# A change to a kernel

A Trainium2 kernel in raw Bass. Each change is traced through the code before it is run; then its result is given, and at the end why.

## The inputs

From the reference program:

~~~python
kernel_name = 'mk_hybrid_d1_jaxref_r8_58bbe9'
~~~

The reference program's inputs, by name, type and shape:

~~~text
L0_attn_a_x: float32 [16, 256, 128]
L0_attn_a_wq: float32 [16, 64, 128]
L0_attn_a_wk: float32 [16, 64, 128]
L0_attn_a_wv: float32 [16, 64, 128]
L0_attn_a_wo: float32 [128, 1024]
L0_attn_b_Wq: float32 [128, 128]
L0_attn_b_Wk: float32 [128, 128]
L0_attn_b_Wv: float32 [128, 128]
L0_attn_b_Wo: float32 [128, 128]
L0_attn_b_bo: float32 [128]
L0_ffn_slot_init: float32 [64, 128]
L0_ffn_w1: float32 [256, 64]
L0_ffn_b1: float32 [64]
L0_ffn_w2: float32 [64, 64]
L0_ffn_b2: float32 [64]
L0_ffn_tau: float32 [1]
L0_ffn_Wih: float32 [384, 128]
L0_ffn_Whh: float32 [384, 128]
L0_ffn_bih: float32 [384]
L0_ffn_bhh: float32 [384]
L0_ffn_wq: float32 [128, 32]
L0_ffn_bq: float32 [32]
L0_ffn_wk: float32 [128, 32]
L0_ffn_bk: float32 [32]
L0_ffn_wv: float32 [128, 128]
L0_ffn_bv: float32 [128]
L0_ffn_ln_g: float32 [128]
L0_ffn_ln_b: float32 [128]
L0_ffn_wvp: float32 [128, 128]
L0_ffn_bvp: float32 [128]
L0_ffn_wo: float32 [128, 128]
L0_ffn_bo: float32 [128]
~~~

## The kernel

This version passes the check below. Parts that the changes do not touch are left out, as marked.

~~~python
import concourse.bass as bass
from concourse import mybir
from contextlib import ExitStack
import numpy as np
F32 = mybir.dt.float32
F16 = mybir.dt.float16
BF16 = mybir.dt.bfloat16
ACT = mybir.ActivationFunctionType
ALU = mybir.AluOpType
X_AXIS = mybir.AxisListType.X
NB, SEQ, D = 16, 256, 128
NT = NB * SEQ // 128
QT = SEQ // 128
H = 16
EA = 64
EB = D // H
GA = H // 4
NS, TOPK, DQ, DH = 64, 8, D // 4, D // 2
EPS = 1e-5
V_UP = 32.0
CHUNKS = 2
CB = NB // CHUNKS
CT = CB * QT
PAIRS = CB // 2
MASKED = -1e30
TAKEN = -3e38
W = EA + 1
ROLLS = H // 2
class Chain:
    def __init__(self, eng, sem):
        self.eng, self.sem, self.count, self.looped = eng, sem, 0, 0
    def link(self, ins):
        self.count += 1
        ins.then_inc(self.sem, 1)
        self.eng.wait_ge(self.sem, self.looped + self.count)
    def enter(self, trip, per):
        self.looped, self.before, self.per = trip * per, self.count, per
    def leave(self, trips):
        assert self.count - self.before == self.per, (self.count - self.before, self.per)
        self.looped, self.count = 0, self.before + trips * self.per
def a_steps(first=False, last=False):
    steps = []
    for g in range(GA):
        prepare = not (last and g == GA - 1)
        begun = not (first and g == 0)
        def put(cond, *new):
            steps.extend((kind, g, n) for kind, n in new if cond)
# ... lines 48 to 69 left out
def b_steps(par, former=True, before=True, ahead=True, ahead2=True):
    one, two = ahead, ahead2
    steps = []
    def put(cond, *names):
        if cond:
            steps.extend((n[0], par, n[1]) if isinstance(n, tuple) else (n, par, 0) for n in names)
    put(True, "soft")
    put(two, "norm")
    put(one, "v", ("roll", 0), ("roll", 1))
    put(before, "yt")
    put(former, ("gather", 1), "normal")
    put(two, "apply")
# ... lines 82 to 85 left out
    put(True, "sumexp")
    put(one, ("roll", 4), ("dots", 0), ("roll", 5))
    put(before, "add")
    put(one, ("roll", 6), ("flip", 0))
    put(two, "xt")
    put(one, ("roll", 7), ("dots", 1))
    put(True, ("gather", 0))
    put(two, "qk")
    put(one, ("flip", 1))
    return steps
A_PROLOGUE = [("norm", 3, 0), ("apply", 3, 0), ("xt", 3, 0), ("qk", 3, 0), ("qk", 3, 1), ("lo", 3, 0),
              ("lo", 3, 1), ("masks", 3, 0), ("max", 3, 0), ("v", 3, 0), ("vlo", 3, 0), ("masks", 3, 1), ("max", 3, 1)]
A_EPILOGUE = [("turn", 0, 0), ("pv", 0, 0), ("pv", 0, 1), ("normal", 0, 0), ("turn", 1, 0), ("project", 1, 0)]
B_PROLOGUE = [("norm", 0, 0), ("apply", 0, 0), ("xt", 0, 0), ("qk", 0, 0), ("v", 1, 0)]
for m in range(ROLLS):
    B_PROLOGUE += [("roll", 1, m)] + ([("dots", 1, m // 4)] if m % 4 == 3 else [])
B_PROLOGUE += [("flip", 1, 0), ("flip", 1, 1), ("norm", 1, 0), ("apply", 1, 0), ("xt", 1, 0), ("qk", 1, 0)]
B_EPILOGUE = [("yt", 0, 0), ("project", 0, 0), ("gather", 0, 1), ("normal", 0, 0), ("ffn_stats", 0, 0), ("add", 0, 0),
              ("ffn_apply", 0, 0), ("yt", 1, 0), ("project", 1, 0), ("add", 1, 0)]
R_STEPS = ("qk", "v", "turn", "project", "xt", "yt")
def fills_of(steps):
    return [s for s in steps if s[0] in R_STEPS]
A_PLAN = [(A_PROLOGUE, -1, None), (a_steps(first=True), 0, None), (a_steps(), 1, NB - 2),
          (a_steps(last=True), NB - 1, None), (A_EPILOGUE, NB, None)]
B_PLAN = [(B_PROLOGUE, -1, None), (b_steps(0, former=False, before=False) + b_steps(1, before=False), 0, None),
# ... lines 111 to 113 left out
F_PLAN = [("stats", 1), ("hidden", 0), ("apply", 1), ("logits", 0), ("hidden", 1),
          ("logits", 1), ("top", 0), ("alpha", 0), ("read", 0), ("top", 1), ("slots", 0), ("inputs", 0), ("alpha", 1),
          ("read", 1), ("gates", 0), ("slots", 1), ("inputs", 1)]
LATER = ["gates", "candidate", "new", "qkv", "scores", "probs", "attend", "ynorm", "values", "out"]
# ... lines 118 to 120 left out
class Fill:
    def __init__(self, number, looped, former):
        self.bank, self.count, self.former = number % 2, number + 1 + looped, former
def run_plan(eng, plan, do, chain=None, per=0):
    number, history = 0, []
    for steps, index, trips in plan:
        mine = fills_of(steps)
        if trips:
            assert len(mine) % 2 == 0 and [f[0] for f in history[-2:]] == mine[-2:]
            with eng.Fori(0, trips) as i:
                if chain:
                    chain.enter(i, per)
                past, k = [(f, index - 1 + i) for f in mine[-2:]], 0
                for step in steps:
                    fill = None
                    if step[0] in R_STEPS:
                        fill = Fill(number + k, i * len(mine), past[-2])
                        past.append((step, index + i))
                        k += 1
                    do(step, index + i, fill)
            if chain:
                chain.leave(trips)
            history += [(f, index + trips - 1) for f in mine]
            number += trips * len(mine)
        else:
            for step in steps:
                fill = None
                if step[0] in R_STEPS:
                    fill = Fill(number, 0, history[-2] if len(history) >= 2 else None)
                    history.append((step, index))
                    number += 1
                do(step, index, fill)
PACK_NAMES = {
# ... lines 154 to 160 left out
def build(nc, x_in, w_in, shapes, scratch, out):
    ctx = ExitStack()
    with ctx:
        def sb(name, shape, dt=F32, stage=ctx):
            return stage.enter_context(nc.sbuf_tensor(name, shape, dt))
        def sem(name):
            return ctx.enter_context(nc.semaphore(name))
# ... lines 168 to 177 left out
                    **dict(zip("ab", shape[1:-1])))
                column += size
        ident, identb = w["ident"], w["identb"]
        ones = sb("ones", [128, 128])
        a_wqk_h, a_wqk_l = sb("a_wqk_h", [128, 8, 2, 128], F16), sb("a_wqk_l", [128, 8, 2, 128], F16)
        a_wv_h, a_wv_l = sb("a_wv_h", [128, H * EA], F16), sb("a_wv_l", [128, H * EA], F16)
        b_w_h, b_w_l = sb("b_w_h", [128, 3, 128], F16), sb("b_w_l", [128, 3, 128], F16)
# ... lines 185 to 192 left out
        X = sb("X", [128, NT, D])
        stats, mv = sb("stats", [128, NT, 6]), sb("mv", [128, NT, 2])
        veps, rstd = sb("veps", [128, NT]), sb("rstd", [128, NT])
        zeros, minus_m, shift = sb("zeros", [128, QT]), sb("minus_m", [128, QT]), sb("shift", [128, QT])
# ... lines 197 to 203 left out
        with ExitStack() as in_f:
# ... lines 205 to 208 left out
            CHUNK_BUFFERS = {
# ... lines 210 to 230 left out
        b_qt = sb("b_qt", [128, 2, SEQ])
        b_kh, b_kl = sb("b_kh", [128, 2, SEQ], F16), sb("b_kl", [128, 2, SEQ], F16)
        b_prod = sb("b_prod", [128, ROLLS, 2, SEQ])
        b_st = sb("b_st", [128, 2, 2 * SEQ])
        b_v = sb("b_v", [128, 2, QT, EB, 2 * H])
        b_e = sb("b_e", [128, 2, QT, H, H])
        b_m, b_rs = sb("b_m", [128, QT, H]), sb("b_rs", [128, 2, QT, H])
        b_w8 = sb("b_w8", [128, QT, H, EB, H])
        b_s = sb("b_s", [128, 2, QT, H * EB])
        b_o = sb("b_o", [128, QT, H, EB])
        b_y, b_yt = sb("b_y", [128, 2, QT, D]), sb("b_yt", [128, SEQ])
        banks = ctx.enter_context(nc.psum_tensor("PS", [128, 8, 512], F32))
        PS = [banks[:, i, :] for i in range(8)]
        R, T, M, O = PS[0:2], PS[2:4], PS[4:6], PS[6:8]
        TT, MM, OO = banks[:, 2:4, :], banks[:, 4:6, :], banks[:, 6:8, :]
# ... lines 246 to 250 left out
        set_mm, set_ev, consts_set = sem("set_mm"), sem("set_ev"), sem("consts_set")
        def mm3(pe, dst, ah, al, bh, bl, start, stop):
            pe.matmul(dst, ah, bh, start=start, stop=False, skip_group_check=True)
            pe.matmul(dst, ah, bl, start=False, stop=False, skip_group_check=True)
            return pe.matmul(dst, al, bh, start=False, stop=stop, skip_group_check=True)
        def wait(eng, semaphore, value):
            if not (isinstance(value, int) and value <= 0):
                eng.wait_ge(semaphore, value)
        def one_tile(t):
            return slice(t, t + 1) if isinstance(t, int) else bass.ds(t, 1)
        def norm_stats(dve, link, X, tile, n, o=0):
            for t in range(n):
                ins = dve.bn_stats(stats[:, o + t, :], X[:, one_tile(tile + t), :].rearrange("p a d -> p (a d)"))
            link(ins)
            dve.memset(gate[:, :], 0.0)
            for t in range(n):
                ins = dve.bn_aggr(mv[:, o + t, :], stats[:, o + t, :])
            return ins
        def norm_rstd(pool, link, n, o=0):
            link(pool.tensor_tensor(veps[:, o:o + n], mv[:, o:o + n, 1], eps[:, 0:n], ALU.add))
            return pool.tensor_tensor(rstd[:, o:o + n], veps[:, o:o + n], minus_half[:, 0:n], ALU.pow)
        def norm_apply(dve, X, tile, n, dst, o=0):
            for t in range(n):
                ins = dve.tensor_scalar(dst[:, t, 0:D], X[:, one_tile(tile + t), :].rearrange("p a d -> p (a d)"),
                                        mv[:, o + t, 0:1], rstd[:, o + t:o + t + 1], ALU.subtract, ALU.mult)
            return ins
# ... lines 277 to 281 left out
        def early_norm(dve, link, kind, rep):
            k = rep * CHUNKS + 1
            if kind == "ffn_stats":
                norm_stats(dve, link, X, 0, CT, CT).then_inc(f["stats"], 1)
            else:
                dve.wait_ge(f["rstd"], k)
                norm_apply(dve, X, 0, CT, f_xs[0], CT).then_inc(f["normed"], 1)
        def early_rstd(pool, link, rep):
            pool.wait_ge(f["stats"], rep * CHUNKS + 1)
            norm_rstd(pool, link, CT, CT).then_inc(f["rstd"], 1)
# ... lines 292 to 298 left out
        def a_read(step, b):
            kind, g, j = step
            u = GA * b + g
            return {"qk": (a_lo, 2 * (u + 1) + j + 1), "v": (a_values, u + 2),
                    "turn": (a_turned, u - 1), "project": (a_added, b), "xt": (a_xl, b + 2)}[kind]
        def half(par):
            return slice(64 * par, 64 * par + 64)
# ... lines 306 to 415 left out
            def do(step, b, fill):
                kind, g, j = step
                u = GA * b + g
                me, nx = g % 2, (g + 1) % 2
                if kind in ("xt", "qk", "v", "turn"):
                    act.wait_ge(a_filled, fill.count)
                    src = R[fill.bank]
                if kind == "xt":
                    act.activation(xh[:, :], src[:, 0:SEQ], ACT.Copy).then_inc(a_xh, 1)
                elif kind == "qk":
                    act.activation(a_qk_h[:, nx, j, :, :].rearrange("p z t -> p (z t)"), src[:, :],
                                   ACT.Copy).then_inc(a_hi, 1)
                elif kind == "v":
                    act.activation(a_vh[:, (g + 1) % GA, :, :, 0:EA], src[:, :].rearrange("p (t h e) -> p t h e", t=QT, h=4),
                                   ACT.Copy).then_inc(a_vhi, 1)
                elif kind == "exps":
                    act.wait_ge(a_exp_mm, 2 * u + j + 1)
                    act.activation((a_p0, a_p1)[j][:, me, :, :, :].rearrange("p a h q -> p a (h q)"),
                                   TT[:, :, 0:512 - 256 * j], ACT.Exp, scale=EA ** -0.5)
                elif kind == "exph":
                    act.activation((a_ph0, a_ph1)[j][:, me, :, :, :].rearrange("p a h q -> p a (h q)"),
                                   TT[:, :, 0:512 - 256 * j], ACT.Exp, scale=EA ** -0.5).then_inc(a_exped, 1)
                elif kind == "turn":
                    c = 2 * ((g - 2) % GA)
                    act.activation(a_ot[:, c:c + 2, :], src[:, :].rearrange("p (c t) -> p c t", c=2),
                                   ACT.Copy).then_inc(a_turned, 1)
            run_plan(act, A_PLAN, do)
        def a_vector(dve, chain):
            link, split = chain.link, {}
            def do(step, b, fill):
                kind, g, j = step
                u = GA * b + g
                me, nx = g % 2, (g + 1) % 2
                if kind in ("ffn_stats", "ffn_apply"):
                    early_norm(dve, link, kind, 0)
                elif kind == "norm":
                    if isinstance(b, int) and b == 0:
                        dve.wait_ge(x_late, 16)
                    norm_stats(dve, link, X, (b + 1) * QT, QT).then_inc(a_stats, 1)
                elif kind == "apply":
                    dve.wait_ge(a_rstd, b + 2)
                    norm_apply(dve, X, (b + 1) * QT, QT, xn).then_inc(a_normed, 1)
                elif kind == "xt":
                    dve.wait_ge(a_xh, b + 2)
                    dve.tensor_tensor(xl[:, :], R[fill.bank][:, 0:SEQ], xh[:, :], ALU.subtract).then_inc(a_xl, 1)
                elif kind == "qk":
                    split[j] = fill.bank
                elif kind == "lo":
                    dve.wait_ge(a_hi, 2 * (u + 1) + j + 1)
                    dve.tensor_tensor(a_qk_l[:, nx, j, :, :].rearrange("p z t -> p (z t)"), R[split[j]][:, :],
                                      a_qk_h[:, nx, j, :, :].rearrange("p z t -> p (z t)"),
                                      ALU.subtract).then_inc(a_lo, 1)
                elif kind == "v":
                    split[2] = fill.bank
                elif kind == "vlo":
                    dve.wait_ge(a_vhi, u + 2)
                    dve.tensor_tensor(a_vl[:, (g + 1) % GA, :, :, :], R[split[2]][:, :].rearrange("p (t h e) -> p t h e", t=QT, h=4),
                                      a_vh[:, (g + 1) % GA, :, :, 0:EA], ALU.subtract).then_inc(a_values, 1)
                elif kind == "max":
                    dve.wait_ge(a_max_mm, 2 * (u + 1) + j + 1)
                    dve.tensor_reduce(a_nm[:, nx, j, :].rearrange("p (a h) -> p a h", a=2)[:, :, 0:2],
                                      MM[:, :, 0:256 * (j + 1)].rearrange("p a (h k) -> p a h k", h=2),
                                      X_AXIS, ALU.max, negate=True).then_inc(a_maxed, 1)
                elif kind == "maxrow":
                    dve.wait_ge(a_row_mm, u + 1)
                    dve.tensor_copy(a_nmt[:, me, :], a_row[:, 0:SEQ]).then_inc(a_maxrow, 1)
                elif kind == "normal":
                    dve.wait_ge(a_pv, 2 * u)
                    o = OO[:, :, 0:4 * W].rearrange("p q (h e) -> p q h e", h=4)
                    link(dve.reciprocal(a_rs[:, :, :], o[:, :, :, EA:EA + 1].rearrange("p q h a -> p q (h a)")))
                    dve.tensor_tensor(a_o[:, nx, :, :, :], o[:, :, :, 0:EA],
                                      a_rs[:, :, :].unsqueeze(3).to_broadcast([128, QT, 4, EA]),
                                      ALU.mult).then_inc(a_normal, 1)
                elif kind == "project":
                    dve.wait_ge(a_filled, fill.count)
                    xb = X[:, bass.ds((b - 1) * QT, QT), :]
                    dve.tensor_tensor(xb, R[fill.bank][:, 0:SEQ].rearrange("p (t d) -> p t d", t=QT), xb,
                                      ALU.add).then_inc(a_added, 1)
            run_plan(dve, A_PLAN, do, chain, 1 + GA)
            dve.wait_ge(a_added, NB)
        def a_gpsimd(pool, chain):
            def do(step, b, fill):
                kind, g, j = step
                u = GA * b + g
                if kind == "ffn_stats":
                    early_rstd(pool, chain.link, 0)
                elif kind == "norm":
                    pool.wait_ge(a_stats, b + 2)
                    norm_rstd(pool, chain.link, QT).then_inc(a_rstd, 1)
                elif kind == "exph":
                    pool.wait_ge(a_exped, 2 * u + j + 1)
                    p, ph, pl = ((a_p0, a_ph0, a_pl0), (a_p1, a_ph1, a_pl1))[j]
                    pool.tensor_tensor(*(n[:, g % 2, :, :, :].rearrange("p a h q -> p (a h q)") for n in (pl, p, ph)),
                                       ALU.subtract).then_inc(a_split, 1)
            run_plan(pool, A_PLAN, do, chain, 1)
        b_filled = sem("b_filled")
        b_stats, b_rstd, b_normed = sem("b_stats"), sem("b_rstd"), sem("b_normed")
        b_xh, b_xl, b_hi, b_lo, b_values = sem("b_xh"), sem("b_xl"), sem("b_hi"), sem("b_lo"), sem("b_values")
        b_rolled, b_multiplied, b_dotted = sem("b_rolled"), sem("b_multiplied"), sem("b_dotted")
        b_shifted, b_exped, b_weighed, b_normal = sem("b_shifted"), sem("b_exped"), sem("b_weighed"), sem("b_normal")
        b_raised, b_flipped = sem("b_raised"), sem("b_flipped")
        b_gathered, b_summed, b_divided = sem("b_gathered"), sem("b_summed"), sem("b_divided")
        b_stored, b_loaded, b_turned, b_added = sem("b_stored"), sem("b_loaded"), sem("b_turned"), sem("b_added")
        def rolled_values(par, t, h0, n):
            v = b_v[:, par, t, 0:1, h0:h0 + 1]
            return bass.AP(v.tensor, v.offset, [list(v.ap[0]), [1, n], [2 * H, EB], [1, H]])
        def rolled_exps(par, t, h0, n):
            x = b_e[:, par, t, h0:h0 + 1, 0:1]
            return bass.AP(x.tensor, x.offset, [list(x.ap[0]), [H, n], [0, EB], [1, H]])
        def b_read(step, i):
            kind, par, j = step
            b = 2 * i + par
            return {"qk": (b_lo, b + 3), "v": (b_values, b + 2), "yt": (b_turned, b - 1), "project": (b_added, b - 1),
                    "xt": (b_xl, b + 3)}[kind]
        def b_tensor(pe):
            def do(step, i, fill):
# ... lines 532 to 534 left out
                if fill:
                    dst = R[fill.bank]
                    if fill.former:
                        wait(pe, *b_read(*fill.former))
                if kind == "xt":
                    pe.wait_ge(b_normed, b + 3)
                    for t in range(QT):
                        ins = pe.transpose(dst[:, t * 128:(t + 1) * 128], xn[:, t, :], ident[:, :])
                    ins.then_inc(b_filled, 1)
                elif kind == "qk":
                    pe.wait_ge(b_xl, b + 3)
                    for z in range(2):
                        ins = mm3(pe, dst[:, z * SEQ:(z + 1) * SEQ], b_w_h[:, z, :], b_w_l[:, z, :],
                                  xh[:, :], xl[:, :], z == 0, z == 1)
                    ins.then_inc(b_filled, 1)
                elif kind == "v":
                    for t in range(QT):
                        tok = slice(t * 128, t * 128 + 128)
                        ins = mm3(pe, dst[:, t * 128:(t + 1) * 128], xh[:, tok], xl[:, tok],
                                  b_w_h[:, 2, :], b_w_l[:, 2, :], t == 0, t == 1)
                    ins.then_inc(b_filled, 1)
                elif kind == "roll":
                    m = ROLLS * (b + 1) + j
                    if j == 0:
                        pe.wait_ge(b_lo, b + 2)
                    wait(pe, b_multiplied, m - 1)
                    for e in range(2):
                        pe.matmul(T[j % 2][:, e * SEQ:(e + 1) * SEQ], w["roll"][:, 2 * j + e, :], b_kh[:, nx, :],
# ... lines 563 to 566 left out
                elif kind == "dots":
                    pe.wait_ge(b_multiplied, ROLLS * (b + 1) + 4 * j + 4)
                    wait(pe, b_raised, 2 * b + j + 1)
                    for n in range(4):
                        ins = pe.matmul(M[j][32 * n:32 * n + 32, :], w["heads"][:, :],
                                        b_prod[:, 4 * j + n, :, :].rearrange("p e t -> p (e t)"), start=True, stop=True)
                    ins.then_inc(b_dotted, 1)
                elif kind == "flip":
                    pe.wait_ge(b_raised, 2 * (b + 1) + j + 1)
                    if j == 0:
                        wait(pe, b_shifted, b)
                    for t in range(QT):
                        for e in range(2):
                            ins = pe.matmul(O[nx][:, t * 256 + 128 * j:t * 256 + 128 * j + 128]
                                            .rearrange("p (n e h) -> p n e h", n=4, e=2)[:, :, e, :],
                                            b_st[:, j, e * SEQ + t * 128:e * SEQ + t * 128 + 128],
                                            ident[:, :].rearrange("p (n h) -> p n h", n=4)[:, :, 0:H],
                                            start=True, stop=True)
                    ins.then_inc(b_flipped, 1)
                elif kind == "yt":
                    pe.wait_ge(b_loaded, 16 * (b - 1))
                    for t in range(QT):
                        ins = pe.transpose(dst[:, t * 128:(t + 1) * 128], b_y[:, par, t, :], ident[:, :])
                    ins.then_inc(b_filled, 1)
                elif kind == "project":
                    pe.wait_ge(b_turned, b - 1)
                    for t in range(QT):
                        out_t = dst[:, t * 128:(t + 1) * 128]
                        pe.matmul(out_t, b_yt[:, t * 128:(t + 1) * 128], w["b_wo"][:, :], start=True, stop=False)
                        ins = pe.matmul(out_t, ones[0:1, :], w["b_bo"][:, :], start=False, stop=True)
                    ins.then_inc(b_filled, 1)
            run_plan(pe, B_PLAN, do)
        def b_scalar(act):
            def do(step, i, fill):
                kind, par, j = step
                b = 2 * i + par
                if kind in ("xt", "qk", "v", "yt"):
                    act.wait_ge(b_filled, fill.count)
                    src = R[fill.bank]
                if kind == "xt":
                    act.activation(xh[:, :], src[:, 0:SEQ], ACT.Copy).then_inc(b_xh, 1)
                elif kind == "qk":
                    act.activation(b_qt[:, par, :], src[:, 0:SEQ], ACT.Copy)
                    act.activation(b_kh[:, par, :], src[:, SEQ:2 * SEQ], ACT.Copy).then_inc(b_hi, 1)
                elif kind == "apply":
                    act.wait_ge(b_rstd, b + 3)
                    for t in range(QT):
                        ins = act.activation(xn[:, t, :], X[:, one_tile((b + 2) * QT + t), :].rearrange("p a d -> p (a d)"),
                                             ACT.Identity, scale=rstd[:, t:t + 1], bias=shift[:, t:t + 1])
                    ins.then_inc(b_normed, 1)
                elif kind == "v":
                    wait(act, b_weighed, 2 * b)
                    for n in range(2):
                        ins = act.activation(b_v[:, 1 - par, :, :, n * H:(n + 1) * H],
                                             src[:, 0:SEQ].rearrange("p (t h e) -> p t e h", t=QT, h=H), ACT.Copy)
                    ins.then_inc(b_values, 1)
                elif kind == "dots":
                    act.wait_ge(b_dotted, 2 * (b + 1) + j + 1)
                    act.activation(b_st[:, j, :], M[j][:, :], ACT.Copy).then_inc(b_raised, 1)
                elif kind == "soft":
                    act.wait_ge(b_shifted, b + 1)
                    act.activation(b_e[:, par, :, :, :], b_e[:, par, :, :, :], ACT.Exp, scale=EB ** -0.5).then_inc(b_exped, 1)
                elif kind == "yt":
                    act.activation(b_yt[:, :], src[:, 0:SEQ], ACT.Copy).then_inc(b_turned, 1)
            run_plan(act, B_PLAN, do)
        def b_vector(dve, chain):
            link, bank = chain.link, [None]
            def do(step, i, fill):
                kind, par, j = step
                b = 2 * i + par
                if kind in ("ffn_stats", "ffn_apply"):
                    early_norm(dve, link, kind, 1)
                elif kind == "norm":
                    norm_stats(dve, link, X, (b + 2) * QT, QT).then_inc(b_stats, 1)
                elif kind == "xt":
                    dve.wait_ge(b_xh, b + 3)
                    dve.tensor_tensor(xl[:, :], R[fill.bank][:, 0:SEQ], xh[:, :], ALU.subtract).then_inc(b_xl, 1)
                elif kind == "qk":
                    dve.wait_ge(b_hi, b + 3)
                    dve.tensor_tensor(b_kl[:, par, :], R[fill.bank][:, SEQ:2 * SEQ], b_kh[:, par, :],
                                      ALU.subtract).then_inc(b_lo, 1)
                elif kind == "roll":
                    dve.wait_ge(b_rolled, ROLLS * (b + 1) + j + 1)
                    if j % 4 == 0:
                        wait(dve, b_dotted, 2 * b + j // 4 + 1)
                    dve.tensor_tensor(b_prod[:, j, :, :], T[j % 2][:, :].rearrange("p (e t) -> p e t", e=2),
                                      b_qt[:, 1 - par, :].unsqueeze(1).to_broadcast([128, 2, SEQ]),
                                      ALU.mult).then_inc(b_multiplied, 1)
                elif kind == "soft":
                    dve.wait_ge(b_flipped, 2 * (b + 1))
                    sc = O[par][:, :].rearrange("p (t s h) -> p t h s", t=QT, s=H)
                    link(dve.tensor_reduce(b_m[:, :, :], sc, X_AXIS, ALU.max))
                    dve.tensor_tensor(b_e[:, par, :, :, :], sc, b_m[:, :, :].unsqueeze(3).to_broadcast([128, QT, H, H]),
                                      ALU.subtract).then_inc(b_shifted, 1)
                elif kind == "sumexp":
                    dve.wait_ge(b_exped, b + 1)
                    link(dve.tensor_reduce(b_rs[:, par, :, :], b_e[:, par, :, :, :],
                                           X_AXIS, ALU.add))
                    dve.reciprocal(b_rs[:, par, :, :].rearrange("p t h -> p (t h)"),
                                   b_rs[:, par, :, :].rearrange("p t h -> p (t h)")).then_inc(b_divided, 1)
                elif kind == "gather":
                    dve.wait_ge(b_weighed, 2 * b if j else 2 * b + 1)
                    ins = dve.tensor_reduce(b_s[:, par ^ j, j, :], b_w8[:, j, :, :, :].rearrange("p h e s -> p (h e) s"),
                                            X_AXIS, ALU.add)
                    ins.then_inc((b_gathered, b_summed)[j], 1)
                elif kind == "project":
                    bank[0] = R[fill.bank], fill.count
                elif kind == "add":
                    projected, count = bank[0]
                    dve.wait_ge(b_filled, count)
                    xb = X[:, bass.ds((b - 2) * QT, QT), :]
                    ins = dve.tensor_tensor(xb, projected[:, 0:SEQ].rearrange("p (t d) -> p t d", t=QT), xb, ALU.add)
                    ins.then_inc(b_added, 1)
            run_plan(dve, B_PLAN, do, chain, 2 * 3)
            dve.wait_ge(b_added, NB)
        def b_gpsimd(pool, chain):
            def do(step, i, fill):
                kind, par, j = step
                b = 2 * i + par
                if kind == "ffn_stats":
                    early_rstd(pool, chain.link, 1)
                elif kind == "norm":
                    pool.wait_ge(b_stats, b + 3)
                    pool.tensor_tensor(minus_m[:, :], zeros[:, :], mv[:, 0:QT, 0], ALU.subtract)
                    chain.link(norm_rstd(pool, chain.link, QT))
                    pool.tensor_tensor(shift[:, :], minus_m[:, :], rstd[:, 0:QT], ALU.mult).then_inc(b_rstd, 1)
                elif kind == "normal":
                    pool.wait_ge(b_summed, b)
                    pool.wait_ge(b_divided, b)
                    wait(pool, b_stored, 32 * (b - 1))
                    pool.tensor_tensor(b_o[:, :, :, :].rearrange("p t h e -> p (t h) e"),
                                       b_s[:, 1 - par, :, :].rearrange("p t (h e) -> p (t h) e", e=EB),
                                       b_rs[:, 1 - par, :, :].rearrange("p t h -> p (t h)").unsqueeze(2)
                                       .to_broadcast([128, QT * H, EB]), ALU.mult).then_inc(b_normal, 1)
                elif kind == "weigh":
                    if j == 0:
                        pool.wait_ge(b_exped, b + 1)
                        pool.wait_ge(b_values, b + 1)
                        wait(pool, b_gathered, b)
                    else:
                        wait(pool, b_summed, b)
                    pool.tensor_tensor(b_w8[:, j, :, :, :], rolled_values(par, j, 0, H), rolled_exps(par, j, 0, H),
                                       ALU.mult).then_inc(b_weighed, 1)
            run_plan(pool, B_PLAN, do, chain, 2 * 2)
        GROUPS = CT // 4
        def f_order(t):
            b, q = divmod(t, QT)
            return (b // 2) * 4 + q * 2 + b % 2
        def f_plan(do, rep):
            for kind, c in F_PLAN:
                do(kind, c, c + rep * CHUNKS + 1)
        def f_banks(c):
            return PS[4 * c:4 * c + 4], (PS[6:8], PS[4:6])[c]
        def f_tensor(pe, rep):
            def do(kind, c, k):
                v = chunk[c]
                B, L = f_banks(c)
# ... lines 724 to 817 left out
            def router(pe, c, k, n):
                pe.wait_ge(f["xt_ev"], (k - 1) * GROUPS + n + 1)
                wait(pe, f["gelu"], (k - 1) * GROUPS + n - 1 if (c or n >= 2) else 0)
                pe.matmul(PS[2 + n % 2][0:DH, :], w["w1a"][:, :], f_xt[:, n * 512:(n + 1) * 512],
                          start=True, stop=True).then_inc(f["h_mm"], 1)
            f_plan(do, rep)
        def f_scalar(act, rep):
            def do(kind, c, k):
                v = chunk[c]
                B = f_banks(c)[0]
                if kind == "hidden":
                    for n in range(GROUPS + 1):
                        if n < GROUPS:
                            act.wait_ge(f["xt_mm"], (k - 1) * GROUPS + n + 1)
                            act.activation(f_xt[:, n * 512:(n + 1) * 512], PS[n % 2][:, :], ACT.Copy).then_inc(f["xt_ev"], 1)
                        if n == 0 and c:
                            act.wait_ge(f["logit_mm"], k - 1)
                        if n >= 1:
                            act.wait_ge(f["h_mm"], (k - 1) * GROUPS + n)
                            act.activation(f_h[0:DH, (n - 1) * 512:n * 512], PS[2 + (n - 1) % 2][0:DH, :], ACT.Gelu,
                                           bias=c1[:, :]).then_inc(f["gelu"], 1)
                elif kind == "alpha":
                    act.wait_ge(f["shifted"], k)
                    act.activation(f_e[:, :, :], f_e[:, :, :], ACT.Exp).then_inc(f["logit_exp"], 1)
                elif kind == "read":
                    act.wait_ge(f["alt_mm"], k)
                    for n in range(2):
                        ins = act.activation(v["alt"][:, 4 * n:4 * n + 4, :].rearrange("p a s -> p (a s)"), B[2 + n][:, :],
                                             ACT.Copy)
                    ins.then_inc(f["alt_ev"], 1)
                elif kind == "inputs":
                    act.wait_ge(f["sit_mm"], k)
                    act.activation(v["sit"][:, :], B[0][:, :], ACT.Copy).then_inc(f["sit"], 1)
                elif kind == "gates":
                    act.wait_ge(f["gates"], k)
                    act.activation(v["r"][:, :], v["r"][:, :], ACT.Tanh, scale=0.5)
                    act.activation(v["zg"][:, :], v["zg"][:, :], ACT.Tanh, scale=0.5).then_inc(f["gates_tanh"], 1)
                elif kind == "candidate":
                    act.wait_ge(f["n_in"], k)
                    act.activation(v["n"][:, :], v["n"][:, :], ACT.Tanh, bias=w["bih"][:, 2:3]).then_inc(f["n_tanh"], 1)
                elif kind == "qkv":
                    act.wait_ge(f["qk_mm"], k)
                    act.activation(v["q"][:, :], B[0][0:DQ, :], ACT.Identity, bias=w["bqk"][0:DQ, :]).then_inc(f["q"], 1)
                elif kind == "scores":
                    act.wait_ge(f["score"], k)
                    act.activation(v["s"][:, :, :], v["s"][:, :, :], ACT.Exp, scale=DQ ** -0.5).then_inc(f["score_exp"], 1)
                elif kind == "probs":
                    act.wait_ge(f["pt_mm"], k)
                    act.activation(v["pt"][:, :], B[0][:, :], ACT.Copy).then_inc(f["pt"], 1)
                elif kind == "ynorm":
                    act.wait_ge(f["yt_mm"], k)
                    act.activation(v["yt"][:, :], B[2][:, :], ACT.Copy).then_inc(f["yt"], 1)
            f_plan(do, rep)
        def f_vector(dve, rep, chain):
            link = chain.link
            def pairs(ap):
                return ap.rearrange("p (a d) -> p a d", a=PAIRS)
            def slots(ap):
                return ap.rearrange("p (b s) -> p b s", s=NS)
            def do(kind, c, k):
                v = chunk[c]
                B, L = f_banks(c)
# ... lines 880 to 978 left out
                elif kind == "out":
                    for n in range(4):
# ... lines 981 to 984 left out
                        dve.tensor_tensor(xs, B[n][:, :].rearrange("p (a e) -> p a e", a=2), xs,
                                          ALU.add).then_inc(f["added"], 1)
            f_plan(do, rep)
            dve.wait_ge(f["added"], (rep + 1) * CHUNKS * 4)
        def f_gpsimd(pool, rep, chain):
            def do(kind, c, k):
                if kind == "stats":
                    pool.wait_ge(f["stats"], k)
                    norm_rstd(pool, chain.link, CT).then_inc(f["rstd"], 1)
                elif kind == "attend":
                    pool.wait_ge(f["ystats"], k)
                    norm_rstd(pool, chain.link, PAIRS, c * CT).then_inc(f["yrstd"], 1)
            f_plan(do, rep)
        def set_tensor(pe):
# ... lines 999 to 1008 left out
            pe.matmul(PS[5][:, 0:128], cmid_rows[:, :], w["wo"], start=True, stop=False)
            pe.matmul(PS[5][:, 0:128], ones[0:1, :], w["bo"], start=False, stop=True).then_inc(set_mm, 1)
            pe.wait_ge(consts_set, 1)
        def set_vector(dve, link):
# ... lines 1013 to 1020 left out
            dve.tensor_copy(bv_rows[:, :], PS[3][:, 0:128])
            dve.tensor_scalar(wcomb[:, :], PS[7][:, 0:128], w["ln_g"], None, ALU.mult).then_inc(set_ev, 1)
            link(dve.scalar_tensor_tensor(inv_tau[:, 0:1], w["tau"], -1.0, w["tau"], ALU.mult, ALU.max))
            link(dve.tensor_scalar(inv_tau[:, 0:1], inv_tau[:, 0:1], 0.1, None, ALU.add))
            link(dve.reciprocal(inv_tau[:, 1:2], inv_tau[:, 0:1]))
            dve.tensor_scalar(w2s[:, :], w["w2b"], inv_tau[:, 1:2], None, ALU.mult)
            link(dve.tensor_copy(b_w_h[:, :, :], w["b_wqkv"]))
            dve.tensor_tensor(b_w_l[:, :, :], w["b_wqkv"], b_w_h[:, :, :], ALU.subtract)
            dve.wait_ge(set_mm, 2)
            dve.tensor_tensor(c1[:, :], PS[4][0:DH, 0:1], w["b1"], ALU.add)
            dve.tensor_copy(crow[:, :], PS[5][:, 0:128]).then_inc(consts_set, 1)
        block = ctx.enter_context(nc.Block())
        @block.sync
        def _(sp):
            early = 2 * QT
            sp.dma_start(X[:, 0:early, :], x_in[:, 0:early, :]).then_inc(x_early, 16)
            for n in ("first", "masks"):
                sp.dma_start(packs[n][:, :], w_in[n]).then_inc(a_loaded, 16)
            sp.dma_start(X[:, early:NT, :], x_in[:, early:NT, :]).then_inc(x_late, 16)
            for n in ("rest", "rolls"):
                sp.dma_start(packs[n][:, :], w_in[n]).then_inc(w_loaded, 16)
            for b in range(NB):
                slot = scratch[b % 2]
                sp.wait_ge(b_normal, b + 1)
                if b >= 2:
                    sp.wait_ge(b_loaded, 16 * (b - 1))
# ... lines 1047 to 1050 left out
                if b >= 2:
                    sp.wait_ge(b_turned, b - 1)
                sp.dma_start(b_y[:, b % 2, :, :], slot.rearrange("(t g) s e -> t (g s e)", t=QT)
                             .rearrange("t (p d) -> p t d", d=D)).then_inc(b_loaded, 16)
# ... lines 1055 to 1077 left out
        def _(act):
            act.wait_ge(dve_set, 1)
            a_scalar(act)
            act.wait_ge(consts_set, 1)
            f_scalar(act, 0)
            b_scalar(act)
            f_scalar(act, 1)
# ... lines 1085 to 1103 left out
        def _(pe):
            pe.wait_ge(pool_set, 1)
            pe.wait_ge(dve_set, 1)
            a_tensor(pe)
            set_tensor(pe)
            f_tensor(pe, 0)
            b_tensor(pe)
            f_tensor(pe, 1)
# ... lines 1112 to 1115 left out
    roll = np.zeros((128, H, 128), np.float16)
# ... lines 1117 to 1129 left out
def kernel(**inputs):
    import concourse.bacc as bacc
    from concourse.bass_utils import run_bass_kernel_spmd
    def get(name):
        return np.asarray(inputs[name])
    def ffn(name):
        return get("L0_ffn_" + name)
    def column(v):
        return v.reshape(-1, 1)
    def flat_t(v):
        return v.reshape(H * EA, D).T
# ... lines 1141 to 1165 left out
    x_in = nc.dram_tensor("x_dram", list(x.shape), F32, kind="ExternalInput").ap()
    w_in = {}
    for pack, names in PACK_NAMES.items():
# ... lines 1169 to 1175 left out
        w_in[pack] = nc.dram_tensor(pack + "_dram", list(a.shape), mybir.dt.from_np(a.dtype), kind="ExternalInput").ap()
    out = nc.dram_tensor("out_dram", list(x.shape), F32, kind="ExternalOutput").ap()
    scratch = nc.dram_tensor("scratch_dram", [2, H, SEQ, EB], F32, kind="Internal").ap()
# ... lines 1179 to 1182 left out
~~~

## The check

Each version is built for the chip and then run in the instruction-level simulator with its race detector on. The run must end, and the outputs must be finite and agree with the reference within bounds. A version can fail by a data race, a semaphore race, a deadlock, NaN or inf, wrong values, a read of memory that it has not written, or a refusal by the build. The simulator fills memory that was never written with NaN and refuses most reads of bytes that still belong to an earlier tile. The race detector takes semaphore waits and drains, with what follows from them, as order. Queue order serves between TensorE's matmuls and transposes, except in the row-tile case below; on another engine it does not order a compute instruction's write after an earlier compute instruction's read, whatever the distance. It also counts as data races, when nothing orders them, two engines on one PSUM bank and 32-partition quadrant, reads included; two matmuls from different row tiles of one tiling mode into one bank and quadrant; and two Pool instructions in which different Q7 cores both read or both write the same 16 partitions, the cores being counted from each operand's start partition. A wait on an engine's compute instruction covers its earlier compute instructions. Most reads of SBUF or PSUM bytes last written under another tensor's name are refused, padding included.

## Change 1, to the kernel above

~~~diff
--- before.py
+++ after.py
@@ -73,9 +73,11 @@
     def put(cond, *names):
         if cond:
             steps.extend((n[0], par, n[1]) if isinstance(n, tuple) else (n, par, 0) for n in names)
+    put(one, "v", "early")
     put(True, "soft")
     put(two, "norm")
-    put(one, "v", ("roll", 0), ("roll", 1))
+    put(True, "shift")
+    put(one, ("roll", 0), ("roll", 1))
     put(before, "yt")
     put(former, ("gather", 1), "normal")
     put(two, "apply")
@@ -86,9 +88,9 @@
     put(True, "sumexp")
     put(one, ("roll", 4), ("dots", 0), ("roll", 5))
     put(before, "add")
-    put(one, ("roll", 6), ("flip", 0))
+    put(one, ("roll", 6), ("flip", 0), ("roll", 7))
     put(two, "xt")
-    put(one, ("roll", 7), ("dots", 1))
+    put(one, ("dots", 1))
     put(True, ("gather", 0))
     put(two, "qk")
     put(one, ("flip", 1))
@@ -96,7 +98,7 @@
 A_PROLOGUE = [("norm", 3, 0), ("apply", 3, 0), ("xt", 3, 0), ("qk", 3, 0), ("qk", 3, 1), ("lo", 3, 0),
               ("lo", 3, 1), ("masks", 3, 0), ("max", 3, 0), ("v", 3, 0), ("vlo", 3, 0), ("masks", 3, 1), ("max", 3, 1)]
 A_EPILOGUE = [("turn", 0, 0), ("pv", 0, 0), ("pv", 0, 1), ("normal", 0, 0), ("turn", 1, 0), ("project", 1, 0)]
-B_PROLOGUE = [("norm", 0, 0), ("apply", 0, 0), ("xt", 0, 0), ("qk", 0, 0), ("v", 1, 0)]
+B_PROLOGUE = [("norm", 0, 0), ("apply", 0, 0), ("xt", 0, 0), ("qk", 0, 0), ("v", 1, 0), ("early", 1, 0)]
 for m in range(ROLLS):
     B_PROLOGUE += [("roll", 1, m)] + ([("dots", 1, m // 4)] if m % 4 == 3 else [])
 B_PROLOGUE += [("flip", 1, 0), ("flip", 1, 1), ("norm", 1, 0), ("apply", 1, 0), ("xt", 1, 0), ("qk", 1, 0)]
@@ -178,7 +180,8 @@
                     **dict(zip("ab", shape[1:-1])))
                 column += size
         ident, identb = w["ident"], w["identb"]
-        ones = sb("ones", [128, 128])
+        ones, ones_h = sb("ones", [128, 128]), sb("ones_h", [1, 128], F16)
+        b_bo_h, b_bo_l = sb("b_bo_h", [1, D], F16), sb("b_bo_l", [1, D], F16)
         a_wqk_h, a_wqk_l = sb("a_wqk_h", [128, 8, 2, 128], F16), sb("a_wqk_l", [128, 8, 2, 128], F16)
         a_wv_h, a_wv_l = sb("a_wv_h", [128, H * EA], F16), sb("a_wv_l", [128, H * EA], F16)
         b_w_h, b_w_l = sb("b_w_h", [128, 3, 128], F16), sb("b_w_l", [128, 3, 128], F16)
@@ -234,7 +237,7 @@
         b_st = sb("b_st", [128, 2, 2 * SEQ])
         b_v = sb("b_v", [128, 2, QT, EB, 2 * H])
         b_e = sb("b_e", [128, 2, QT, H, H])
-        b_m, b_rs = sb("b_m", [128, QT, H]), sb("b_rs", [128, 2, QT, H])
+        b_nm, b_rs = sb("b_nm", [128, QT, H], BF16), sb("b_rs", [128, 2, QT, H])
         b_w8 = sb("b_w8", [128, QT, H, EB, H])
         b_s = sb("b_s", [128, 2, QT, H * EB])
         b_o = sb("b_o", [128, QT, H, EB])
@@ -510,9 +513,10 @@
             run_plan(pool, A_PLAN, do, chain, 1)
         b_filled = sem("b_filled")
         b_stats, b_rstd, b_normed = sem("b_stats"), sem("b_rstd"), sem("b_normed")
+        b_q = sem("b_q")
         b_xh, b_xl, b_hi, b_lo, b_values = sem("b_xh"), sem("b_xl"), sem("b_hi"), sem("b_lo"), sem("b_values")
         b_rolled, b_multiplied, b_dotted = sem("b_rolled"), sem("b_multiplied"), sem("b_dotted")
-        b_shifted, b_exped, b_weighed, b_normal = sem("b_shifted"), sem("b_exped"), sem("b_weighed"), sem("b_normal")
+        b_maxed, b_shifted, b_exped, b_weighed, b_normal = sem("b_maxed"), sem("b_shifted"), sem("b_exped"), sem("b_weighed"), sem("b_normal")
         b_raised, b_flipped = sem("b_raised"), sem("b_flipped")
         b_gathered, b_summed, b_divided = sem("b_gathered"), sem("b_summed"), sem("b_divided")
         b_stored, b_loaded, b_turned, b_added = sem("b_stored"), sem("b_loaded"), sem("b_turned"), sem("b_added")
@@ -525,7 +529,7 @@
         def b_read(step, i):
             kind, par, j = step
             b = 2 * i + par
-            return {"qk": (b_lo, b + 3), "v": (b_values, b + 2), "yt": (b_turned, b - 1), "project": (b_added, b - 1),
+            return {"qk": (b_q, b + 3), "v": (b_values, b + 2), "yt": (b_turned, b - 1), "project": (b_added, b - 1),
                     "xt": (b_xl, b + 3)}[kind]
         def b_tensor(pe):
             def do(step, i, fill):
@@ -553,7 +557,12 @@
                         ins = mm3(pe, dst[:, t * 128:(t + 1) * 128], xh[:, tok], xl[:, tok],
                                   b_w_h[:, 2, :], b_w_l[:, 2, :], t == 0, t == 1)
                     ins.then_inc(b_filled, 1)
-                elif kind == "roll":
+                elif kind == "shift":
+                    pe.wait_ge(b_maxed, b + 1)
+                    pe.matmul(O[par][:, :].rearrange("p (t s h) -> p t s h", t=QT, s=H), identb[:, :],
+                              b_nm[:, :, :].unsqueeze(2).to_broadcast([128, QT, H, H]), start=False, stop=True,
+                              skip_group_check=True).then_inc(b_shifted, 1)
+                elif kind == "early" or kind == "roll" and j > 0:
                     m = ROLLS * (b + 1) + j
                     if j == 0:
                         pe.wait_ge(b_lo, b + 2)
@@ -574,14 +583,14 @@
                 elif kind == "flip":
                     pe.wait_ge(b_raised, 2 * (b + 1) + j + 1)
                     if j == 0:
-                        wait(pe, b_shifted, b)
+                        wait(pe, b_exped, b)
                     for t in range(QT):
                         for e in range(2):
                             ins = pe.matmul(O[nx][:, t * 256 + 128 * j:t * 256 + 128 * j + 128]
                                             .rearrange("p (n e h) -> p n e h", n=4, e=2)[:, :, e, :],
                                             b_st[:, j, e * SEQ + t * 128:e * SEQ + t * 128 + 128],
                                             ident[:, :].rearrange("p (n h) -> p n h", n=4)[:, :, 0:H],
-                                            start=True, stop=True)
+                                            start=j == 0 and t == 0 and e == 0, stop=False, skip_group_check=True)
                     ins.then_inc(b_flipped, 1)
                 elif kind == "yt":
                     pe.wait_ge(b_loaded, 16 * (b - 1))
@@ -590,13 +599,22 @@
                     ins.then_inc(b_filled, 1)
                 elif kind == "project":
                     pe.wait_ge(b_turned, b - 1)
+                    for bo in (b_bo_h, b_bo_l):
+                        pe.matmul(dst[:, 0:SEQ].rearrange("p (t d) -> p t d", t=QT), ones_h[:, :],
+                                  bo[:, :].unsqueeze(1).to_broadcast([1, QT, D]), start=bo is b_bo_h, stop=False,
+                                  skip_group_check=True)
                     for t in range(QT):
                         out_t = dst[:, t * 128:(t + 1) * 128]
-                        pe.matmul(out_t, b_yt[:, t * 128:(t + 1) * 128], w["b_wo"][:, :], start=True, stop=False)
-                        ins = pe.matmul(out_t, ones[0:1, :], w["b_bo"][:, :], start=False, stop=True)
+                        pe.matmul(out_t, ident[:, :], X[:, one_tile((b - 2) * QT + t), :].rearrange("p a d -> p (a d)"),
+                                  start=False, stop=False, skip_group_check=True)
+                    for t in range(QT):
+                        out_t = dst[:, t * 128:(t + 1) * 128]
+                        ins = pe.matmul(out_t, b_yt[:, t * 128:(t + 1) * 128], w["b_wo"][:, :], start=False,
+                                        stop=t == QT - 1, skip_group_check=True)
                     ins.then_inc(b_filled, 1)
             run_plan(pe, B_PLAN, do)
         def b_scalar(act):
+            bank = [None]
             def do(step, i, fill):
                 kind, par, j = step
                 b = 2 * i + par
@@ -606,8 +624,9 @@
                 if kind == "xt":
                     act.activation(xh[:, :], src[:, 0:SEQ], ACT.Copy).then_inc(b_xh, 1)
                 elif kind == "qk":
-                    act.activation(b_qt[:, par, :], src[:, 0:SEQ], ACT.Copy)
                     act.activation(b_kh[:, par, :], src[:, SEQ:2 * SEQ], ACT.Copy).then_inc(b_hi, 1)
+                    act.wait_ge(b_lo, b + 3)
+                    act.activation(b_qt[:, par, :], src[:, 0:SEQ], ACT.Copy).then_inc(b_q, 1)
                 elif kind == "apply":
                     act.wait_ge(b_rstd, b + 3)
                     for t in range(QT):
@@ -623,18 +642,28 @@
                 elif kind == "dots":
                     act.wait_ge(b_dotted, 2 * (b + 1) + j + 1)
                     act.activation(b_st[:, j, :], M[j][:, :], ACT.Copy).then_inc(b_raised, 1)
-                elif kind == "soft":
+                elif kind == "shift":
                     act.wait_ge(b_shifted, b + 1)
-                    act.activation(b_e[:, par, :, :, :], b_e[:, par, :, :, :], ACT.Exp, scale=EB ** -0.5).then_inc(b_exped, 1)
+                    act.activation(b_e[:, par, :, :, :], O[par][:, :].rearrange("p (t s h) -> p t h s", t=QT, s=H),
+                                   ACT.Exp, scale=EB ** -0.5).then_inc(b_exped, 1)
+                elif kind == "project":
+                    bank[0] = R[fill.bank], fill.count
+                elif kind == "add":
+                    projected, count = bank[0]
+                    act.wait_ge(b_filled, count)
+                    act.activation(X[:, bass.ds((b - 2) * QT, QT), :], projected[:, 0:SEQ]
+                                   .rearrange("p (t d) -> p t d", t=QT), ACT.Copy).then_inc(b_added, 1)
                 elif kind == "yt":
                     act.activation(b_yt[:, :], src[:, 0:SEQ], ACT.Copy).then_inc(b_turned, 1)
             run_plan(act, B_PLAN, do)
         def b_vector(dve, chain):
-            link, bank = chain.link, [None]
+            link = chain.link
             def do(step, i, fill):
                 kind, par, j = step
                 b = 2 * i + par
                 if kind in ("ffn_stats", "ffn_apply"):
+                    if kind == "ffn_stats":
+                        dve.wait_ge(b_added, NB // 2)
                     early_norm(dve, link, kind, 1)
                 elif kind == "norm":
                     norm_stats(dve, link, X, (b + 2) * QT, QT).then_inc(b_stats, 1)
@@ -647,6 +676,8 @@
                                       ALU.subtract).then_inc(b_lo, 1)
                 elif kind == "roll":
                     dve.wait_ge(b_rolled, ROLLS * (b + 1) + j + 1)
+                    if j == 0:
+                        dve.wait_ge(b_q, b + 2)
                     if j % 4 == 0:
                         wait(dve, b_dotted, 2 * b + j // 4 + 1)
                     dve.tensor_tensor(b_prod[:, j, :, :], T[j % 2][:, :].rearrange("p (e t) -> p e t", e=2),
@@ -655,9 +686,7 @@
                 elif kind == "soft":
                     dve.wait_ge(b_flipped, 2 * (b + 1))
                     sc = O[par][:, :].rearrange("p (t s h) -> p t h s", t=QT, s=H)
-                    link(dve.tensor_reduce(b_m[:, :, :], sc, X_AXIS, ALU.max))
-                    dve.tensor_tensor(b_e[:, par, :, :, :], sc, b_m[:, :, :].unsqueeze(3).to_broadcast([128, QT, H, H]),
-                                      ALU.subtract).then_inc(b_shifted, 1)
+                    dve.tensor_reduce(b_nm[:, :, :], sc, X_AXIS, ALU.max, negate=True).then_inc(b_maxed, 1)
                 elif kind == "sumexp":
                     dve.wait_ge(b_exped, b + 1)
                     link(dve.tensor_reduce(b_rs[:, par, :, :], b_e[:, par, :, :, :],
@@ -669,15 +698,7 @@
                     ins = dve.tensor_reduce(b_s[:, par ^ j, j, :], b_w8[:, j, :, :, :].rearrange("p h e s -> p (h e) s"),
                                             X_AXIS, ALU.add)
                     ins.then_inc((b_gathered, b_summed)[j], 1)
-                elif kind == "project":
-                    bank[0] = R[fill.bank], fill.count
-                elif kind == "add":
-                    projected, count = bank[0]
-                    dve.wait_ge(b_filled, count)
-                    xb = X[:, bass.ds((b - 2) * QT, QT), :]
-                    ins = dve.tensor_tensor(xb, projected[:, 0:SEQ].rearrange("p (t d) -> p t d", t=QT), xb, ALU.add)
-                    ins.then_inc(b_added, 1)
-            run_plan(dve, B_PLAN, do, chain, 2 * 3)
+            run_plan(dve, B_PLAN, do, chain, 2 * 2)
             dve.wait_ge(b_added, NB)
         def b_gpsimd(pool, chain):
             def do(step, i, fill):
@@ -1024,7 +1045,10 @@
             link(dve.tensor_scalar(inv_tau[:, 0:1], inv_tau[:, 0:1], 0.1, None, ALU.add))
             link(dve.reciprocal(inv_tau[:, 1:2], inv_tau[:, 0:1]))
             dve.tensor_scalar(w2s[:, :], w["w2b"], inv_tau[:, 1:2], None, ALU.mult)
+            dve.memset(ones_h[:, :], 1.0)
+            dve.tensor_copy(b_bo_h[:, :], w["b_bo"])
             link(dve.tensor_copy(b_w_h[:, :, :], w["b_wqkv"]))
+            dve.tensor_tensor(b_bo_l[:, :], w["b_bo"], b_bo_h[:, :], ALU.subtract)
             dve.tensor_tensor(b_w_l[:, :, :], w["b_wqkv"], b_w_h[:, :, :], ALU.subtract)
             dve.wait_ge(set_mm, 2)
             dve.tensor_tensor(c1[:, :], PS[4][0:DH, 0:1], w["b1"], ALU.add)
~~~

### Trace

1. The hunks, in order.
 - `b_steps`: "v" and new "early" lead; new "shift" after "norm"; roll 7 moves before "xt". `B_PROLOGUE` gains ("early",1,0).
 - New SBUF `ones_h`, `b_bo_h`, `b_bo_l`; `b_m` becomes bf16 `b_nm`. New semaphores `b_q`, `b_maxed`. `b_read["qk"]` becomes `b_q`.
 - PE: roll 0 runs at "early"; "shift" adds `b_nm` into `O[par]`; flip has one start per bank; "project" adds bias and X into R.
 - ACT: `b_qt` written after `b_lo`; exp reads O directly; "add" writes X.
 - DVE: ffn wait, roll 0 wait on `b_q`, soft only reduces, add removed, links per trip 2*2. Setup writes the three fp16 tensors.

2. Step routing. `put(one, "v", "early")` yields ("early", par, 0), so j = 0. `elif kind == "early" or kind == "roll" and j > 0` issues rolls 0..7 once each on PE; DVE keeps ("roll",0) to multiply. ACT and Pool have no "early" branch. ACT no longer answers to "soft", and "shift" is answered by PE and ACT only. The body of the roll after its first matmul is partly left out (lines 563 to 566); it is untouched.

3. Can early overwrite T[0] too soon? For b = 5, m = 48 and `wait(pe, b_multiplied, m - 1)` needs 47 products, which includes number 46 counted from 0, the former block's roll 6 and T[0]'s last reader. For b = -1, m = 0 and no wait arises; that is as the first roll was placed before. `b_lo >= b + 2` is 1 in the prologue, met by the first qk. Closed.

4. R fills. The order among R steps still starts with v, and no other R step is moved past another, so banks and formers keep their meaning. For qk, ACT writes `b_kh`, incs `b_hi`; DVE waits `b_hi`, reads the bank, incs `b_lo`; ACT waits `b_lo, b + 3`, reads columns 0:SEQ, incs `b_q`. The two engines never read the bank together, and PE's refill waits for `b_q`, which covers both. `b_qt[par]` is rewritten after `b_lo`, behind DVE's earlier rolls of that buffer. Roll 0's `dve.wait_ge(b_q, b + 2)`: prologue 1, block 0's write; middle b = 6 needs 8, made by qk in step 5 (5 + 3). It matches.

5. The scores' bits. Only flip j = 0, t = 0, e = 0 has start. It clears the 2 KiB bank on all four quadrants, as M = 128. The columns t*256 + 128*j + 32*n + 16*e + h cover 2*2*4*2*16 = 512, each once. The other seven flips find clear bits and overwrite, which the Trainium skill's PSUM page states for a matmul without `first_mm`. All bits are then set, so shift adds. Only the flips and shift write that bank in between; the other parity has its own bank. DVE's read before shift is a synchronised read in mid-group, which the same page allows. This part holds.

6. Shift operands. `identb` by `b_nm` broadcast to (t, s, h) is 512 columns, one bank, bf16 with `identb`, whose dtype line is left out; its name and use suggest bf16. `b_nm` [128, QT, H] unsqueezed at 2 gives per (t, h) the same value for every s. The rounding of the maximum to bf16 shifts numerator and sum alike, so the softmax is unchanged. Might a bf16 output of `tensor_reduce` be refused? It is a max, not a sum, so nothing accumulates in low precision.

7. Chain on O and `b_nm`. Soft waits `b_flipped, 2*(b+1)`; reduce incs `b_maxed`; shift waits b+1; exp waits `b_shifted` b+1. Next soft rewrites `b_nm` after flip 1 of step b, which PE issues after shift(b), so its wait covers that read. Flip 0 into O[nx] waits `b_exped, b`, i.e. block b-1's exp, the last reader of that bank. At b = 0 and -1 nothing earlier is pending from B.

8. `b_e[par]` is now written by ACT instead of DVE. Old readers: sumexp(b-2) on DVE, covered by `b_maxed` then `b_shifted`; weigh(b-2) on Pool, covered by ACT's `wait(act, b_weighed, 2 * b)` in v. At b = 15 v is absent, but v(14) waited for 28, all weighs through block 13. Ordered.

9. Does ACT's v before exp form a cycle? v(b) needs weighs of b-1, which need exp(b-1), `b_values`, and gathers whose needs lie in step b-1 or earlier. PE's shift(b) waits only on DVE's soft(b), behind step b-1. ACT at qk waits for DVE's qk, after gather 0, which needs Pool's weigh 0 and thus exp(b), already earlier on ACT. Roll 7 precedes xt on both PE and DVE; flip 0 waits for ACT's dots 0, which does not depend on roll 7. Lines 82 to 85 are left out but unaltered. No cycle appears.

10. Project. The fp16 bias pair writes 256 columns; the first starts and the rest accumulate on set bits. K = 1 at partition 0 is legal, with output 128 by 256. Then `ident` by X tile (b-2)*2+t in fp32, then `b_yt`. The sum equals the former projection + bias + X. First in-loop b = 2 gives tiles 0 and 1; the epilogue's b = 16, 17 give blocks 14, 15.

11. X order. PE's read follows the first FFN's DVE writes through `b_stats`, `b_rstd`, `b_normed`. ACT's write waits `b_filled` of project, covering PE's read, and through PE's xt its own much earlier apply read, so queue order on ACT is not relied upon. The early FFN reads tiles 0..15, blocks 0..7; `dve.wait_ge(b_added, NB // 2)` asks for 8, exactly those. The end wait `b_added >= NB` remains on DVE. PE's refill after project waits `b_added, b - 1`, and add(b) makes count b-1.

12. Entering the second FFN, does PE refill R under ACT's last add? `f_tensor` waits are left out. DVE's former add stood after ffn_apply too, so whichever wait orders the bank, `b_added` or a DVE increment after its NB wait, still covers ACT's read. O's last ACT read reaches PE through `b_exped`, Pool, the stores and `b_loaded`.

13. Setup. `b_bo_h` copy precedes a linked copy, so the wait covers it before `b_bo_l` reads it. `consts_set` then covers all for PE. Where `w["b_bo"]` is loaded lies in left-out lines; the neighbouring reads are of the same kind. Links per half: norm 1, sumexp 1; two halves 4 = `2 * 2`. Space grows by under 1 KiB.

14. Weighing: no fault found. The riskiest new access is ACT's write of X after PE's read, closed by `act.wait_ge(b_filled, count)`; next is accumulation onto the flips, closed by the single start. Residual doubt lies in left-out lines and the bf16 reduce. The forecast is a pass.

Verdict before the run: it passes the check (chance of passing: 82 in 100).

### Result

The version passed the check. It also gave the right result on a Trainium2 chip.

## Why change 1 passed

A near version read memory that it had not written, or went out of bounds:

~~~text
RuntimeError: Attempt to read data for sbuf tensor ones_h (id: 118) accessed memory that's potentially conflicting with
  - f_n0 (line 167, 
~~~

From that version to this one:

~~~diff
--- before.py
+++ after.py
@@ -181,5 +181,6 @@
                 column += size
         ident, identb = w["ident"], w["identb"]
-        ones = sb("ones", [128, 128])
+        ones, ones_h = sb("ones", [128, 128]), sb("ones_h", [1, 128], F16)
+        b_bo_h, b_bo_l = sb("b_bo_h", [1, D], F16), sb("b_bo_l", [1, D], F16)
         a_wqk_h, a_wqk_l = sb("a_wqk_h", [128, 8, 2, 128], F16), sb("a_wqk_l", [128, 8, 2, 128], F16)
         a_wv_h, a_wv_l = sb("a_wv_h", [128, H * EA], F16), sb("a_wv_l", [128, H * EA], F16)
@@ -238,5 +239,4 @@
         b_e = sb("b_e", [128, 2, QT, H, H])
         b_nm, b_rs = sb("b_nm", [128, QT, H], BF16), sb("b_rs", [128, 2, QT, H])
-        b_bo_h, b_bo_l, ones_h = sb("b_bo_h", [1, D], F16), sb("b_bo_l", [1, D], F16), sb("ones_h", [1, 128], F16)
         b_w8 = sb("b_w8", [128, QT, H, EB, H])
         b_s = sb("b_s", [128, 2, QT, H * EB])
~~~

The easiest break was where three new constants live. `ones_h`, `b_bo_h` and `b_bo_l` are written once, in `set_vector` before `consts_set`, and PE reads them in B's "project"; PE runs `f_tensor(pe, 0)` between those two points. This version declares them beside `ones` and `b_w_h`, before `with ExitStack() as in_f:`. The near version declared them after `b_nm, b_rs`, below that block, and was refused: a read of `ones_h` met bytes of `f_n0`. So that later space is shared with the F stage's chunk buffers, and writing `f_n0` likely replaced the ones before "project" read them. The B work buffers such as `b_prod` may sit there because B rewrites them after F; a constant set beforehand may not. The rule, from the check, is that most reads of bytes last written under another tensor's name are refused. The stage that `f_n0` is entered in is not printed.

The new arithmetic stands by other lines: `start=j == 0 and t == 0 and e == 0` leaves every score column's bit set, so the "shift" matmul adds, as the PSUM page states; `b_hi` and `b_lo` keep DVE and ACT apart on the qk bank, `b_maxed` and `b_shifted` on the score banks, and `b_q` and `b_exped` hold PE's refills of them back. It also gave the right result on a chip.

The trace in hindsight. Steps 3, 4, 5, 7, 8 and 11 carried the forecast; their counts recompute (47 products at m = 48, 8 matmuls for 512 columns, 28 weighs, `b_added` 8). The gap is step 13: it follows the setup writes as far as `consts_set` and adds up the space, but never asks whether the new constants' bytes survive the first F stage, which is where the near version failed. Step 14 accordingly names another access as riskiest. Step 6 (dtype of `identb`), step 9 (lines 82 to 85), step 12 (waits of `f_tensor`) and step 13 (load of `b_bo`) rested on left-out lines; the pass settles these for this kernel, the bf16 reduce among them.

To carry over. When a change adds a constant written at setup and read in a later stage, check that its declaration stands outside memory that a stage in between reuses, not only that its write is ordered before its read.
